# A change to a kernel

A Trainium2 kernel in Tile for eight cores. Each change is traced through the code before it is run; then its result is given, and at the end why.

## The inputs

From the reference program:

~~~python
kernel_name = 'mk_decoder_postln_d1_seqx_r8_d5aff5'
~~~

The reference program's inputs, by name, type and shape, before any split over the cores:

~~~text
x: bfloat16 [64, 64, 256]
ctx_2048: bfloat16 [64, 64, 256]
mask_1xSxS2_ff0: bfloat16 [1, 64, 64]
L0_attn_qkv: bfloat16 [256, 768]
L0_attn_o_proj: bfloat16 [256, 256]
L0_attn_gamma: bfloat16 [256]
L0_attn_beta: bfloat16 [256]
L0_xattn_Wq: bfloat16 [256, 2048]
L0_xattn_bq: bfloat16 [2048]
L0_xattn_Wk: bfloat16 [256, 512]
L0_xattn_bk: bfloat16 [512]
L0_xattn_Wv: bfloat16 [256, 512]
L0_xattn_bv: bfloat16 [512]
L0_xattn_Wo: bfloat16 [2048, 256]
L0_xattn_qn_w: bfloat16 [128]
L0_xattn_kn_w: bfloat16 [128]
L0_ffn_gate_w: bfloat16 [64, 256]
L0_ffn_gu_w: bfloat16 [64, 128, 256]
L0_ffn_dp_w: bfloat16 [64, 256, 64]
L0_ffn_sh_gate_w: bfloat16 [64, 256]
L0_ffn_sh_up_w: bfloat16 [64, 256]
L0_ffn_sh_down_w: bfloat16 [256, 64]
L0_ffn_sh_gate1_w: bfloat16 [1, 256]
~~~

## The kernel

This version passes the check below.

~~~python
import math
from contextlib import ExitStack
import concourse.bass as bass
from concourse import mybir
from concourse.kernels.custom_comms.mesh import tile_mesh_allgather_device
F32 = mybir.dt.float32
BF = mybir.dt.bfloat16
ALU = mybir.AluOpType
AF = mybir.ActivationFunctionType
AX = mybir.AxisListType
GROUPS = [list(range(8))]
SH = ("core_a", "core_b", "hbm")
NT = 4
def input_shard_spec():
    return {
        "x": (SH, None, None),
        "ctx_2048": (SH, None, None),
        "L0_ffn_gu_w": (None, SH, None),
        "L0_ffn_dp_w": (None, SH, None),
    }
def interleave(*gens):
    gens = list(gens)
    while gens:
        for g in list(gens):
            if next(g, "end") == "end":
                gens.remove(g)
def skewed(gens, skew):
    live = dict(enumerate(gens))
    step = 0
    while live:
        for t in list(live):
            if step >= t * skew and next(live[t], "end") == "end":
                del live[t]
        step += 1
def kernel(tc, ins, outs):
    nc = tc.nc
    out = outs[0]
    V, S, G, T = nc.vector, nc.scalar, nc.gpsimd, nc.tensor
    with ExitStack() as st:
        sb = st.enter_context(tc.sbuf_pool(name="const", bufs=1))
        wk = st.enter_context(tc.sbuf_pool(name="work", bufs=2))
        w4 = st.enter_context(tc.sbuf_pool(name="work4", bufs=4))
        w1 = st.enter_context(tc.sbuf_pool(name="work1", bufs=1))
        wb = st.enter_context(tc.sbuf_pool(name="big", bufs=12))
        wm = st.enter_context(tc.sbuf_pool(name="mid", bufs=6))
        psT = st.enter_context(tc.psum_pool(name="psT", bufs=2))
        psA = st.enter_context(tc.psum_pool(name="psA", bufs=5))
        psG = psA
        psO = st.enter_context(tc.psum_pool(name="psO", bufs=1))
        S.preload_act_table_set("natural_log_exp_and_others")
        def load(name, shape, src, eng=None, dt=BF):
            t = sb.tile(shape, dt, name=name)
            (eng or nc.sync).dma_start(out=t[:], in_=src)
            return t
        xf = ins["x"].rearrange("b s h -> (b s) h")
        x_sb = load("x_sb", [128, NT, 256], xf.rearrange("(t p) h -> p t h", p=128))
        rows = sb.tile([6, 128], BF, name="rows")
        S.dma_start(out=rows[0:2, :], in_=ins["L0_attn_gamma"].rearrange("(k p) -> k p", p=128))
        S.dma_start(out=rows[2:4, :], in_=ins["L0_attn_beta"].rearrange("(k p) -> k p", p=128))
        qkv = load("qkv", [128, 2, 768], ins["L0_attn_qkv"].rearrange("(k p) n -> p k n", p=128))
        ctx = load("ctx", [128, NT, 256], ins["ctx_2048"].rearrange("b s h -> (b s) h").rearrange("(t p) h -> p t h", p=128))
        rows2 = sb.tile([4, 128], BF, name="rows2")
        S.dma_start(out=rows2[0:1, :], in_=ins["L0_xattn_qn_w"][:].unsqueeze(0))
        S.dma_start(out=rows2[1:2, :], in_=ins["L0_xattn_kn_w"][:].unsqueeze(0))
        S.dma_start(out=rows2[2:4, :], in_=ins["L0_ffn_sh_gate1_w"].rearrange("o (k p) -> (o k) p", p=128))
        Wk = load("Wk", [128, 2, 512], ins["L0_xattn_Wk"].rearrange("(k p) n -> p k n", p=128))
        brow = sb.tile([128, 3072], BF, name="brow")
        V.memset(brow[:], 0.0)
        G.dma_start(out=brow[0:1, 2048:2560], in_=ins["L0_xattn_bk"][:].unsqueeze(0))
        G.dma_start(out=brow[0:1, 2560:3072], in_=ins["L0_xattn_bv"][:].unsqueeze(0))
        G.dma_start(out=brow[0:1, 0:2048], in_=ins["L0_xattn_bq"][:].unsqueeze(0))
        msk = sb.tile([128, 64], BF, name="msk")
        for i in range(2):
            G.dma_start(out=msk[i * 64:(i + 1) * 64, :], in_=ins["mask_1xSxS2_ff0"][0])
        Wv = load("Wv", [128, 2, 512], ins["L0_xattn_Wv"].rearrange("(k p) n -> p k n", p=128))
        wo1 = load("wo1", [128, 2, 256], ins["L0_attn_o_proj"].rearrange("(k p) n -> p k n", p=128))
        gun = wb.tile([128, 8, 256], BF, name="gun", tag="b")
        dpn = wb.tile([128, 32, 64], BF, name="dpn", tag="b")
        gv = ins["L0_ffn_gu_w"].rearrange("e (q j) h -> j e q h", j=2)
        for j in range(2):
            nc.sync.dma_start(out=gun[j * 64:(j + 1) * 64, :, :], in_=gv[j])
        Wq = w1.tile([128, 2, 2048], BF, name="Wq", tag="wqe")
        nc.sync.dma_start(out=Wq[:], in_=ins["L0_xattn_Wq"].rearrange("(k p) n -> p k n", p=128))
        for j in range(2):
            nc.sync.dma_start(out=dpn[j * 64:(j + 1) * 64, :, :], in_=ins["L0_ffn_dp_w"][:, :, :])
        Wo = load("Wo", [128, 16, 256], ins["L0_xattn_Wo"].rearrange("(k p) n -> p k n", p=128))
        gwn = load("gwn", [64, 256], ins["L0_ffn_gate_w"][:, :])
        shn = sb.tile([128, 256], BF, name="shn")
        nc.sync.dma_start(out=shn[0:64, :], in_=ins["L0_ffn_sh_gate_w"][:, :])
        nc.sync.dma_start(out=shn[64:128, :], in_=ins["L0_ffn_sh_up_w"][:, :])
        shd = load("shd", [128, 2, 64], ins["L0_ffn_sh_down_w"].rearrange("(k p) i -> p k i", k=2))
        ident = sb.tile([128, 128], BF, name="ident")
        G.memset(ident[:], 0.0)
        G.affine_select(out=ident[:], in_=ident[:], compare_op=ALU.not_equal, fill=1.0, base=0,
                        pattern=[[-1, 128]], channel_multiplier=1)
        cm = sb.tile([128, 128], F32, name="cm")
        G.memset(cm[:], 0.0)
        G.affine_select(out=cm[:], in_=cm[:], compare_op=ALU.is_ge, fill=-1e30, base=0,
                        pattern=[[-1, 128]], channel_multiplier=1)
        G.affine_select(out=cm[:, 0:64], in_=cm[:, 0:64], compare_op=ALU.is_ge, fill=-1e30, base=63,
                        pattern=[[0, 64]], channel_multiplier=-1)
        ones = sb.tile([128, 1], BF, name="ones")
        V.memset(ones[:], 1.0)
        orow = sb.tile([128, 128], BF, name="orow")
        V.memset(orow[:], 1.0)
        e5 = sb.tile([128, 1], F32, name="e5")
        V.memset(e5[:], 1e-5)
        e6 = sb.tile([128, 1], F32, name="e6")
        V.memset(e6[:], 1e-6)
        lsc = sb.tile([128, 1], F32, name="lsc")
        V.memset(lsc[:], -0.5 * math.log(128.0))
        def rstd_of(dst, var, eps, scale=1.0, bias2=None):
            S.activation(dst, var, AF.Ln, bias=eps[:], scale=scale)
            if bias2 is None:
                S.activation(dst, dst, AF.Exp, scale=-0.5)
            else:
                S.activation(dst, dst, AF.Exp, scale=-0.5, bias=bias2[:])
        def ln_stats(y):
            stt = w4.tile([128, 6], F32, name="bnst")
            V.bn_stats(out=stt[:], in_=y)
            mv = w4.tile([128, 2], F32, name="bnmv")
            V.bn_aggr(out=mv[:], in_=stt[:])
            rs = w4.tile([128, 1], F32, name="bnrs")
            rstd_of(rs[:], mv[:, 1:2], e5)
            return mv, rs
        def ln_apply(eng, dst, y, mv, rs):
            eng.tensor_scalar(out=dst, in0=y, scalar1=mv[:, 0:1], scalar2=rs[:], op0=ALU.subtract, op1=ALU.mult)
        tpp = psT.tile([128, 6], BF, name="tp")
        T.transpose(tpp[:], rows[:], ident[0:6, 0:6])
        prA = sb.tile([128, 6], F32, name="prA")
        V.tensor_copy(out=prA[:, 0:4], in_=tpp[:, 0:4])
        gam = [prA[:, k:k + 1] for k in range(2)]
        bet = [prA[:, 2 + k:3 + k] for k in range(2)]
        xnT = sb.tile([128, 2, 512], BF, name="xnT")
        for t in range(NT):
            xn = wk.tile([128, 256], BF, name="xn")
            mv, rs = ln_stats(x_sb[:, t, :])
            ln_apply(V, xn[:], x_sb[:, t, :], mv, rs)
            tp = psT.tile([128, 2, 128], BF, name="tp")
            for k in range(2):
                T.transpose(tp[:, k, :], xn[:, k * 128:(k + 1) * 128], ident[:])
            for k in range(2):
                V.tensor_scalar(out=xnT[:, k, t * 128:(t + 1) * 128], in0=tp[:, k, :], scalar1=gam[k],
                                scalar2=bet[k], op0=ALU.mult, op1=ALU.add)
        x2x = wb.tile([128, NT, 256], F32, name="x2x", tag="b")
        G.tensor_tensor(out=x2x[:], in0=x_sb[:], in1=x_sb[:], op=ALU.add)
        qk1 = wb.tile([128, 4, 512], BF, name="qk1", tag="b")
        for m in range(4):
            ps = psA.tile([128, 512], F32, name="mm", tag="mm")
            for k in range(2):
                T.matmul(ps[:], lhsT=qkv[:, k, m * 128:(m + 1) * 128], rhs=xnT[:, k, :], start=k == 0, stop=k == 1)
            S.copy(qk1[:, m, :], ps[:])
        v1 = sb.tile([128, NT, 256], BF, name="v1")
        for t2 in range(2):
            ps = psA.tile([128, 512], F32, name="mm", tag="mm")
            for u in range(2):
                t = t2 * 2 + u
                for k in range(2):
                    T.matmul(ps[:, u * 256:(u + 1) * 256], lhsT=xnT[:, k, t * 128:(t + 1) * 128],
                             rhs=qkv[:, k, 512:768], start=k == 0, stop=k == 1)
            S.copy(v1[:, t2 * 2:t2 * 2 + 2, :].rearrange("p t n -> p (t n)"), ps[:])
        x1f = sb.tile([128, NT, 256], F32, name="x1f")
        x1 = sb.tile([128, NT, 256], BF, name="x1")
        x2 = sb.tile([128, NT, 256], F32, name="x2")
        x2T = sb.tile([128, 2, 512], BF, name="x2T")
        WT = sb.tile([128, 512], BF, name="WT")
        sg = sb.tile([128, NT], F32, name="sg")
        def self_tile(t):
            ts = slice(t * 128, (t + 1) * 128)
            sps = psA.tile([128, 128], F32, name="mm", tag="mm")
            for k in range(2):
                T.matmul(sps[:], lhsT=qk1[:, k, ts], rhs=qk1[:, 2 + k, ts], start=k == 0, stop=k == 1)
            ssb = wk.tile([128, 128], F32, name="ssb")
            V.scalar_tensor_tensor(out=ssb[:], in0=sps[:], scalar=1.0 / 16, in1=cm[:], op0=ALU.mult, op1=ALU.add)
            mx = w4.tile([128, 1], F32, name="mx1")
            V.tensor_reduce(out=mx[:], in_=ssb[:], axis=AX.X, op=ALU.max, negate=True)
            yield
            p1 = wk.tile([128, 128], BF, name="p1")
            sm = w4.tile([128, 1], F32, name="sm1")
            S.activation(p1[:], ssb[:], AF.Exp, bias=mx[:], accum_out=sm[:])
            V.reciprocal(out=sm[:], in_=sm[:])
            tp = psT.tile([128, 128], BF, name="tp")
            T.transpose(tp[:], p1[:], ident[:])
            pT = wk.tile([128, 128], BF, name="pT1")
            V.tensor_copy(out=pT[:], in_=tp[:])
            yield
            aps = psA.tile([128, 2, 128], F32, name="mm", tag="mm")
            for k in range(2):
                T.matmul(aps[:, k, :], lhsT=v1[:, t, k * 128:(k + 1) * 128], rhs=pT[:], start=True, stop=True)
            aT = wk.tile([128, 2, 128], BF, name="aT1")
            S.copy(aT[:], aps[:])
            yield
            ops = psA.tile([128, 256], F32, name="mm", tag="mm")
            for k in range(2):
                T.matmul(ops[:], lhsT=aT[:, k, :], rhs=wo1[:, k, :], start=k == 0, stop=k == 1)
            y = w4.tile([128, 256], F32, name="y")
            V.scalar_tensor_tensor(out=y[:], in0=ops[:], scalar=sm[:], in1=x2x[:, t, :], op0=ALU.mult, op1=ALU.add)
            mv, rs = ln_stats(y[:])
            ln_apply(V, x1[:, t, :], y[:], mv, rs)
            ln_apply(G, x1f[:, t, :], y[:], mv, rs)
            yield
        interleave(*[self_tile(t) for t in range(NT)])
        tpp = psT.tile([128, 4], BF, name="tp")
        T.transpose(tpp[:], rows2[:], ident[0:4, 0:4])
        prB = sb.tile([128, 4], F32, name="prB")
        V.tensor_copy(out=prB[:], in_=tpp[:])
        wqk = sb.tile([128, 1], F32, name="wqk")
        V.tensor_tensor(out=wqk[:], in0=prB[:, 0:1], in1=prB[:, 1:2], op=ALU.mult)
        gul = wb.tile([128, 2, 8, 128], BF, name="gul", tag="b")
        for k in range(2):
            tp = psT.tile([128, 8, 128], BF, name="tp")
            for q in range(8):
                T.transpose(tp[:, q, :], gun[:, q, k * 128:(k + 1) * 128], ident[:])
            S.copy(gul[:, k], tp[:])
        dpl = wb.tile([128, 32, 32], BF, name="dpl", tag="b")
        for j in range(2):
            js = slice(j * 64, (j + 1) * 64)
            G.tensor_copy(out=dpl[js], in_=dpn[js].rearrange("p h (q j) -> p j q h", j=2)[:, j])
        guT = sb.tile([128, 8, 2048], BF, name="guT")
        tile_mesh_allgather_device(tc, guT[:], gul[:].rearrange("p k q e -> p (k q e)"), "R p f -> S p R f",
                                   replica_groups=GROUPS)
        dpT = sb.tile([128, 8, 1024], BF, name="dpT")
        tile_mesh_allgather_device(tc, dpT[:], dpl[:].rearrange("p q h -> p (q h)"), "R p f -> S p R f",
                                   replica_groups=GROUPS)
        guv = guT[:].rearrange("p r (k q e) -> p r k q e", k=2, q=8)
        dpv = dpT[:].rearrange("p r (q h) -> p q r h", q=32)
        ctxT = sb.tile([128, 2, 512], BF, name="ctxT")
        kT = sb.tile([128, 4, 512], BF, name="kT")
        v2 = sb.tile([128, NT, 512], BF, name="v2")
        def kv_tile(t):
            ts = slice(t * 128, (t + 1) * 128)
            tp = psT.tile([128, 2, 128], BF, name="tp")
            for k in range(2):
                T.transpose(tp[:, k, :], ctx[:, t, k * 128:(k + 1) * 128], ident[:])
            V.tensor_copy(out=ctxT[:, :, ts], in_=tp[:])
            yield
            ps = psA.tile([128, 4, 128], F32, name="mm", tag="mm")
            psf = ps[:].rearrange("p k d -> p (k d)")
            T.matmul(psf, lhsT=orow[:], rhs=brow[:, 2048:2560], start=True, stop=False)
            for k in range(2):
                T.matmul(psf, lhsT=ctxT[:, k, ts], rhs=Wk[:, k, :], start=False, stop=k == 1)
            ksq = wk.tile([128, 4, 128], BF, name="ksq")
            S.activation(ksq[:], ps[:], AF.Square)
            kss = w4.tile([128, 4], F32, name="kss")
            V.tensor_reduce(out=kss[:], in_=ksq[:], axis=AX.X, op=ALU.add)
            rstd_of(kss[:], kss[:], e6, 1.0 / 128, lsc)
            kn = wk.tile([128, 4, 128], BF, name="kn")
            V.tensor_tensor(out=kn[:], in0=ps[:], in1=kss[:].unsqueeze(2).to_broadcast([128, 4, 128]), op=ALU.mult)
            yield
            tp = psT.tile([128, 4, 128], BF, name="tp")
            for k in range(4):
                T.transpose(tp[:, k, :], kn[:, k, :], ident[:])
            S.activation(kT[:, :, ts], tp[:], AF.Copy, scale=wqk[:])
            ps = psA.tile([128, 512], F32, name="mm", tag="mm")
            T.matmul(ps[:], lhsT=orow[:], rhs=brow[:, 2560:3072], start=True, stop=False)
            for k in range(2):
                T.matmul(ps[:], lhsT=ctxT[:, k, ts], rhs=Wv[:, k, :], start=False, stop=k == 1)
            S.copy(v2[:, t, :], ps[:])
            yield
        interleave(*[kv_tile(t) for t in range(NT)])
        gwT = sb.tile([128, 2, 65], BF, name="gwT")
        tp = psT.tile([128, 2, 64], BF, name="tp")
        for k in range(2):
            T.transpose(tp[:, k, :], gwn[:, k * 128:(k + 1) * 128], ident[0:64, 0:64])
        V.tensor_copy(out=gwT[:, :, 0:64], in_=tp[:])
        V.tensor_copy(out=gwT[:, :, 64], in_=prB[:, 2:4])
        shT = sb.tile([128, 2, 128], BF, name="shT")
        tp = psT.tile([128, 2, 128], BF, name="tp")
        for k in range(2):
            T.transpose(tp[:, k, :], shn[:, k * 128:(k + 1) * 128], ident[:])
        V.tensor_copy(out=shT[:], in_=tp[:])
        sps = psT.tile([64, 2, 128], BF, name="tp")
        for k in range(2):
            T.transpose(sps[:, k, :], shd[:, k, :], ident[:])
        sdT = sb.tile([64, 2, 128], BF, name="sdT")
        V.tensor_copy(out=sdT[:], in_=sps[:])
        def cross_tile(t):
            tp = psT.tile([128, 2, 128], BF, name="tp")
            for k in range(2):
                T.transpose(tp[:, k, :], x1[:, t, k * 128:(k + 1) * 128], ident[:])
            x1T = wk.tile([128, 2, 128], BF, name="x1T")
            V.tensor_copy(out=x1T[:], in_=tp[:])
            yield
            qT = wb.tile([128, 2, 16, 64], BF, name="qT", tag="b")
            sq = wb.tile([128, 2, 16, 64], BF, name="sq", tag="b")
            for g in range(4):
                ps = psA.tile([128, 4, 128], F32, name="mm", tag="mm")
                for h in range(4):
                    hh = slice((g * 4 + h) * 128, (g * 4 + h + 1) * 128)
                    T.matmul(ps[:, h, :], lhsT=brow[:, hh], rhs=orow[:], start=True, stop=False)
                    for k in range(2):
                        T.matmul(ps[:, h, :], lhsT=Wq[:, k, hh], rhs=x1T[:, k, :], start=False, stop=k == 1)
                qs = qT[:, :, g * 4:(g + 1) * 4, :]
                S.copy(qs.rearrange("p b h s -> p h b s"), ps[:].rearrange("p h (b s) -> p h b s", b=2))
                G.tensor_tensor(out=sq[:, :, g * 4:(g + 1) * 4, :], in0=qs, in1=qs, op=ALU.mult)
                if g % 2:
                    yield
            ss = psA.tile([128, 8, 2], F32, name="mm", tag="mm")
            for j in range(8):
                for b in range(2):
                    T.matmul(ss[:, j, b:b + 1], lhsT=sq[:, b, 2 * j:2 * j + 2, :].rearrange("p h s -> p (h s)"),
                             rhs=ones[:], start=True, stop=True)
            rq = w4.tile([128, 16], F32, name="rq")
            rstd_of(rq[:], ss[:].rearrange("p j b -> p (j b)"), e6, 1.0 / 128)
            yield
            s2 = wb.tile([128, 16, 64], F32, name="s2", tag="b")
            for hf in range(2):
                ps = psA.tile([128, 8, 64], F32, name="mm", tag="mm")
                for jj in range(4):
                    j = hf * 4 + jj
                    for b in range(2):
                        T.matmul(ps[:, jj * 2 + b, :],
                                 lhsT=qT[:, b, 2 * j:2 * j + 2, :].rearrange("p h s -> p (h s)"),
                                 rhs=kT[:, j // 2, t * 128 + b * 64:t * 128 + b * 64 + 64], start=True, stop=True)
                h8 = slice(hf * 8, hf * 8 + 8)
                V.tensor_tensor(out=s2[:, h8, :], in0=ps[:],
                                in1=rq[:, h8].unsqueeze(2).to_broadcast([128, 8, 64]), op=ALU.mult)
                G.tensor_tensor(out=s2[:, h8, :], in0=s2[:, h8, :],
                                in1=msk[:].unsqueeze(1).to_broadcast([128, 8, 64]), op=ALU.add)
            yield
            mx = w4.tile([128, 16], F32, name="mx2")
            p = wm.tile([128, 16, 64], BF, name="p2", tag="m")
            sm = w4.tile([128, 16], F32, name="sm2")
            pT = wm.tile([128, 8, 128], BF, name="pT2", tag="m")
            for hf in range(2):
                h8 = slice(hf * 8, hf * 8 + 8)
                V.tensor_reduce(out=mx[:, h8], in_=s2[:, h8, :], axis=AX.X, op=ALU.max)
                V.tensor_tensor(out=s2[:, h8, :], in0=s2[:, h8, :],
                                in1=mx[:, h8].unsqueeze(2).to_broadcast([128, 8, 64]), op=ALU.subtract)
                S.activation(p[:, h8, :], s2[:, h8, :], AF.Exp)
            yield
            for hf in range(2):
                h8 = slice(hf * 8, hf * 8 + 8)
                V.tensor_reduce(out=sm[:, h8], in_=p[:, h8, :], axis=AX.X, op=ALU.add)
                V.reciprocal(out=sm[:, h8], in_=sm[:, h8])
                G.tensor_tensor(out=p[:, h8, :], in0=p[:, h8, :],
                                in1=sm[:, h8].unsqueeze(2).to_broadcast([128, 8, 64]), op=ALU.mult)
            yield
            for hf in range(2):
                tp = psT.tile([128, 4, 128], BF, name="tp")
                for jj in range(4):
                    j = hf * 4 + jj
                    T.transpose(tp[:, jj, :], p[:, 2 * j:2 * j + 2, :].rearrange("p b e -> p (b e)"), ident[:])
                S.copy(pT[:, hf * 4:hf * 4 + 4, :], tp[:])
            yield
            aT = wb.tile([128, 16, 128], BF, name="aT2", tag="b")
            for kp in range(2):
                pss = [psA.tile([128, 2, 256], F32, name="mm", tag="mm") for b in range(2)]
                for kk in range(2):
                    kv = kp * 2 + kk
                    for b in range(2):
                        T.matmul(pss[b][:, kk, :], lhsT=v2[b * 64:b * 64 + 64, t, kv * 128:(kv + 1) * 128],
                                 rhs=pT[b * 64:b * 64 + 64, 2 * kv:2 * kv + 2, :].rearrange("p j c -> p (j c)"),
                                 start=True, stop=True)
                for b in range(2):
                    o = aT[:, kp * 8:kp * 8 + 8, b * 64:b * 64 + 64]
                    i = pss[b][:].rearrange("p k (h s) -> p (k h) s", s=64)
                    S.copy(o, i)
            yield
            ops = psA.tile([128, 256], F32, name="mm", tag="mm")
            for h in range(16):
                T.matmul(ops[:], lhsT=aT[:, h, :], rhs=Wo[:, h, :], start=h == 0, stop=h == 15)
            y = w4.tile([128, 256], F32, name="y")
            V.tensor_tensor(out=y[:], in0=ops[:], in1=x1f[:, t, :], op=ALU.add)
            mv, rs = ln_stats(y[:])
            x2b = wk.tile([128, 256], BF, name="x2b")
            ln_apply(V, x2b[:], y[:], mv, rs)
            ln_apply(G, x2[:, t, :], y[:], mv, rs)
            yield
            ts = slice(t * 128, (t + 1) * 128)
            tp = psT.tile([128, 2, 128], BF, name="tp")
            for k in range(2):
                T.transpose(tp[:, k, :], x2b[:, k * 128:(k + 1) * 128], ident[:])
            V.tensor_copy(out=x2T[:, :, ts], in_=tp[:])
            lps = psA.tile([128, 65], F32, name="mm", tag="mm")
            for k in range(2):
                T.matmul(lps[:], lhsT=x2T[:, k, ts], rhs=gwT[:, k, :], start=k == 0, stop=k == 1)
            lg = wk.tile([128, 65], F32, name="lg")
            V.tensor_copy(out=lg[:], in_=lps[:])
            yield
            m8 = w4.tile([128, 8], F32, name="m8")
            V.max(out=m8[:], in_=lg[:, 0:64])
            zap = wk.tile([128, 64], F32, name="zap")
            V.match_replace(out=zap[:], in_to_replace=m8[:], in_values=lg[:, 0:64], imm_value=-1e30)
            V.tensor_tensor(out=zap[:], in0=zap[:], in1=lg[:, 0:64], op=ALU.not_equal)
            nm = w4.tile([128, 1], F32, name="nm")
            V.tensor_scalar(out=nm[:], in0=m8[:, 0:1], scalar1=-1.0, scalar2=None, op0=ALU.mult)
            e8 = w4.tile([128, 8], F32, name="e8")
            s8 = w4.tile([128, 1], F32, name="s8")
            S.activation(e8[:], m8[:], AF.Exp, bias=nm[:], accum_out=s8[:])
            V.reciprocal(out=s8[:], in_=s8[:])
            ee = wk.tile([128, 64], F32, name="ee")
            S.activation(ee[:], lg[:, 0:64], AF.Exp, bias=nm[:])
            w = wk.tile([128, 2, 64], BF, name="w")
            for j in range(2):
                V.scalar_tensor_tensor(out=w[:, j, :], in0=ee[:], scalar=s8[:], in1=zap[:], op0=ALU.mult, op1=ALU.mult)
            sgt = sg[:, t:t + 1]
            V.tensor_scalar(out=sgt, in0=lg[:, 64:65], scalar1=-80.0, scalar2=None, op0=ALU.max)
            S.activation(sgt, sgt, AF.Exp, scale=-1.0)
            V.tensor_scalar(out=sgt, in0=sgt, scalar1=1.0, scalar2=None, op0=ALU.add)
            V.reciprocal(out=sgt, in_=sgt)
            yield
            tp = psT.tile([128, 128], BF, name="tp")
            T.transpose(tp[:], w[:].rearrange("p j e -> p (j e)"), ident[:])
            V.tensor_copy(out=WT[:, ts], in_=tp[:])
            yield
        outv = out.rearrange("b s h -> (b s) h").rearrange("(r t p) h -> p r t h", r=8, t=NT)
        def moe_half(hf):
            hs = slice(hf * 256, (hf + 1) * 256)
            gus = psG.tile([64, 2, 256], F32, name="gu", tag="mm")
            for g in range(2):
                for k in range(2):
                    T.matmul(gus[:, g, :], lhsT=shT[:, k, g * 64:(g + 1) * 64], rhs=x2T[:, k, hs],
                             start=k == 0, stop=k == 1)
            ssl = wk.tile([64, 256], BF, name="ssl")
            S.activation(ssl[:], gus[:, 0, :], AF.Silu)
            sit = wk.tile([64, 256], BF, name="sit")
            V.tensor_tensor(out=sit[:], in0=gus[:, 1, :], in1=ssl[:], op=ALU.mult)
            ysh = w1.tile([128, 2, 256], F32, name="ysh")
            ps = psG.tile([128, 2, 256], F32, name="gu", tag="mm")
            for u in range(2):
                T.matmul(ps[:, u, :], lhsT=sit[:, u * 128:(u + 1) * 128], rhs=sdT[:].rearrange("p k h -> p (k h)"),
                         start=True, stop=True)
            for u in range(2):
                V.scalar_tensor_tensor(out=ysh[:, u, :], in0=ps[:, u, :], scalar=sg[:, hf * 2 + u:hf * 2 + u + 1],
                                       in1=x2[:, hf * 2 + u, :], op0=ALU.mult, op1=ALU.add)
            ops = psO.tile([128, 2, 8, 32], F32, name="mo")
            for q in range(32):
                gu = psG.tile([128, 2, 256], F32, name="gu", tag="mm")
                for g in range(2):
                    for k in range(2):
                        T.matmul(gu[:, g, :], lhsT=guv[:, g * 4 + q // 8, k, q % 8, :], rhs=x2T[:, k, hs],
                                 start=k == 0, stop=k == 1)
                sl = w4.tile([128, 256], BF, name="sl")
                S.activation(sl[:], gu[:, 0, :], AF.Silu)
                sw = w4.tile([128, 256], BF, name="sw")
                V.tensor_tensor(out=sw[:], in0=sl[:], in1=WT[:, hs], op=ALU.mult)
                it = w4.tile([128, 256], BF, name="it")
                V.tensor_tensor(out=it[:], in0=gu[:, 1, :], in1=sw[:], op=ALU.mult)
                for u in range(2):
                    T.matmul(ops[:, u], lhsT=it[:, u * 128:(u + 1) * 128], rhs=dpv[:, q],
                             start=q == 0 and u == 0, stop=q == 31, skip_group_check=True)
            ob = w1.tile([128, 2, 256], BF, name=f"ob{hf}")
            for u in range(2):
                y = w4.tile([128, 256], F32, name="y")
                V.tensor_tensor(out=y[:], in0=ops[:, u].rearrange("p r h -> p (r h)"), in1=ysh[:, u, :], op=ALU.add)
                mv, rs = ln_stats(y[:])
                ln_apply(V, ob[:, u, :], y[:], mv, rs)
            every = w1.tile([128, 8, 2, 256], BF, name="every", tag="wqe")
            tile_mesh_allgather_device(tc, every[:].rearrange("p r t h -> p r (t h)"),
                                       ob[:].rearrange("p t h -> p (t h)"), "R p f -> S p R f",
                                       replica_groups=GROUPS)
            for u in range(2):
                nc.sync.dma_start(out=outv[:, :, hf * 2 + u, :], in_=every[:, :, u, :])
        skewed([cross_tile(t) for t in range(NT)], 4)
        for hf in range(2):
            moe_half(hf)
~~~

## The check

Each version is built for the chip and then run in the instruction-level simulator with its race detector on. The run must end, and the outputs must be finite and agree with the reference within bounds. A version can fail by a data race, a semaphore race, a deadlock, NaN or inf, wrong values, a read of memory that it has not written, or a refusal by the build. The simulator fills memory that was never written with NaN and refuses most reads of bytes that still belong to an earlier tile. Tile gives a tile its slot at its first write; tiles of one tag take their slots in the order in which the code first writes them, while other ready work may be reordered; a deadlock over slots is found when the kernel is built.

## Change 1, to the kernel above

~~~diff
--- before.py
+++ after.py
@@ -5,6 +5,7 @@
 from concourse.kernels.custom_comms.mesh import tile_mesh_allgather_device
 F32 = mybir.dt.float32
 BF = mybir.dt.bfloat16
+I32 = mybir.dt.int32
 ALU = mybir.AluOpType
 AF = mybir.ActivationFunctionType
 AX = mybir.AxisListType
@@ -24,7 +25,7 @@
         for g in list(gens):
             if next(g, "end") == "end":
                 gens.remove(g)
-def skewed(gens, skew):
+def lock(*gens, skew=0):
     live = dict(enumerate(gens))
     step = 0
     while live:
@@ -32,6 +33,18 @@
             if step >= t * skew and next(live[t], "end") == "end":
                 del live[t]
         step += 1
+        yield
+def chain(*gens):
+    for g in gens:
+        yield from g
+def run(main, *fillers):
+    for _ in main:
+        for g, n in fillers:
+            for _ in range(n):
+                next(g, None)
+    for g, _ in fillers:
+        for _ in g:
+            pass
 def kernel(tc, ins, outs):
     nc = tc.nc
     out = outs[0]
@@ -44,8 +57,8 @@
         wb = st.enter_context(tc.sbuf_pool(name="big", bufs=12))
         wm = st.enter_context(tc.sbuf_pool(name="mid", bufs=6))
         psT = st.enter_context(tc.psum_pool(name="psT", bufs=2))
-        psA = st.enter_context(tc.psum_pool(name="psA", bufs=5))
-        psG = psA
+        psA = st.enter_context(tc.psum_pool(name="psA", bufs=3))
+        psG = st.enter_context(tc.psum_pool(name="psG", bufs=2))
         psO = st.enter_context(tc.psum_pool(name="psO", bufs=1))
         S.preload_act_table_set("natural_log_exp_and_others")
         def load(name, shape, src, eng=None, dt=BF):
@@ -123,6 +136,19 @@
             rs = w4.tile([128, 1], F32, name="bnrs")
             rstd_of(rs[:], mv[:, 1:2], e5)
             return mv, rs
+        def rsqrt(x, n):
+            xs = w4.tile([128, n], F32, name="nwx")
+            V.tensor_scalar(out=xs[:], in0=x[:], scalar1=-0.5, scalar2=None, op0=ALU.mult)
+            y = w4.tile([128, n], F32, name="nwy")
+            yi = y[:].bitcast(I32)
+            V.tensor_scalar(out=yi, in0=x[:].bitcast(I32), scalar1=1, scalar2=None, op0=ALU.logical_shift_right)
+            V.tensor_scalar(out=yi, in0=yi, scalar1=-1, scalar2=0x5F3759DF, op0=ALU.mult, op1=ALU.add)
+            for _ in range(3):
+                a = w4.tile([128, n], F32, name="nwa")
+                V.tensor_tensor(out=a[:], in0=y[:], in1=y[:], op=ALU.mult)
+                V.tensor_tensor(out=a[:], in0=a[:], in1=xs[:], op=ALU.mult)
+                V.scalar_tensor_tensor(out=y[:], in0=a[:], scalar=1.5, in1=y[:], op0=ALU.add, op1=ALU.mult)
+            return y
         def ln_apply(eng, dst, y, mv, rs):
             eng.tensor_scalar(out=dst, in0=y, scalar1=mv[:, 0:1], scalar2=rs[:], op0=ALU.subtract, op1=ALU.mult)
         tpp = psT.tile([128, 6], BF, name="tp")
@@ -132,33 +158,40 @@
         gam = [prA[:, k:k + 1] for k in range(2)]
         bet = [prA[:, 2 + k:3 + k] for k in range(2)]
         xnT = sb.tile([128, 2, 512], BF, name="xnT")
-        for t in range(NT):
+        x2x = wb.tile([128, NT, 256], F32, name="x2x", tag="b")
+        qk1 = wb.tile([128, 4, 512], BF, name="qk1", tag="b")
+        v1 = sb.tile([128, NT, 256], BF, name="v1")
+        def self_pre(t):
             xn = wk.tile([128, 256], BF, name="xn")
             mv, rs = ln_stats(x_sb[:, t, :])
             ln_apply(V, xn[:], x_sb[:, t, :], mv, rs)
+            G.tensor_tensor(out=x2x[:, t, :], in0=x_sb[:, t, :], in1=x_sb[:, t, :], op=ALU.add)
+            yield
             tp = psT.tile([128, 2, 128], BF, name="tp")
             for k in range(2):
                 T.transpose(tp[:, k, :], xn[:, k * 128:(k + 1) * 128], ident[:])
             for k in range(2):
                 V.tensor_scalar(out=xnT[:, k, t * 128:(t + 1) * 128], in0=tp[:, k, :], scalar1=gam[k],
                                 scalar2=bet[k], op0=ALU.mult, op1=ALU.add)
-        x2x = wb.tile([128, NT, 256], F32, name="x2x", tag="b")
-        G.tensor_tensor(out=x2x[:], in0=x_sb[:], in1=x_sb[:], op=ALU.add)
-        qk1 = wb.tile([128, 4, 512], BF, name="qk1", tag="b")
-        for m in range(4):
-            ps = psA.tile([128, 512], F32, name="mm", tag="mm")
-            for k in range(2):
-                T.matmul(ps[:], lhsT=qkv[:, k, m * 128:(m + 1) * 128], rhs=xnT[:, k, :], start=k == 0, stop=k == 1)
-            S.copy(qk1[:, m, :], ps[:])
-        v1 = sb.tile([128, NT, 256], BF, name="v1")
-        for t2 in range(2):
-            ps = psA.tile([128, 512], F32, name="mm", tag="mm")
+            yield
+        def self_proj(P):
+            cs = slice(P * 256, P * 256 + 256)
+            for m in range(2):
+                ps = psA.tile([128, 2, 256], F32, name="mm", tag="mm")
+                for n in range(2):
+                    for k in range(2):
+                        T.matmul(ps[:, n, :], lhsT=qkv[:, k, (m * 2 + n) * 128:(m * 2 + n + 1) * 128],
+                                 rhs=xnT[:, k, cs], start=k == 0, stop=k == 1)
+                S.copy(qk1[:, 2 * m:2 * m + 2, cs], ps[:])
+            yield
+            ps = psA.tile([128, 2, 256], F32, name="mm", tag="mm")
             for u in range(2):
-                t = t2 * 2 + u
+                t = P * 2 + u
                 for k in range(2):
-                    T.matmul(ps[:, u * 256:(u + 1) * 256], lhsT=xnT[:, k, t * 128:(t + 1) * 128],
+                    T.matmul(ps[:, u, :], lhsT=xnT[:, k, t * 128:(t + 1) * 128],
                              rhs=qkv[:, k, 512:768], start=k == 0, stop=k == 1)
-            S.copy(v1[:, t2 * 2:t2 * 2 + 2, :].rearrange("p t n -> p (t n)"), ps[:])
+            S.copy(v1[:, P * 2:P * 2 + 2, :], ps[:])
+            yield
         x1f = sb.tile([128, NT, 256], F32, name="x1f")
         x1 = sb.tile([128, NT, 256], BF, name="x1")
         x2 = sb.tile([128, NT, 256], F32, name="x2")
@@ -199,29 +232,32 @@
             ln_apply(V, x1[:, t, :], y[:], mv, rs)
             ln_apply(G, x1f[:, t, :], y[:], mv, rs)
             yield
-        interleave(*[self_tile(t) for t in range(NT)])
         tpp = psT.tile([128, 4], BF, name="tp")
         T.transpose(tpp[:], rows2[:], ident[0:4, 0:4])
         prB = sb.tile([128, 4], F32, name="prB")
         V.tensor_copy(out=prB[:], in_=tpp[:])
         wqk = sb.tile([128, 1], F32, name="wqk")
         V.tensor_tensor(out=wqk[:], in0=prB[:, 0:1], in1=prB[:, 1:2], op=ALU.mult)
-        gul = wb.tile([128, 2, 8, 128], BF, name="gul", tag="b")
-        for k in range(2):
-            tp = psT.tile([128, 8, 128], BF, name="tp")
-            for q in range(8):
-                T.transpose(tp[:, q, :], gun[:, q, k * 128:(k + 1) * 128], ident[:])
-            S.copy(gul[:, k], tp[:])
-        dpl = wb.tile([128, 32, 32], BF, name="dpl", tag="b")
-        for j in range(2):
-            js = slice(j * 64, (j + 1) * 64)
-            G.tensor_copy(out=dpl[js], in_=dpn[js].rearrange("p h (q j) -> p j q h", j=2)[:, j])
         guT = sb.tile([128, 8, 2048], BF, name="guT")
-        tile_mesh_allgather_device(tc, guT[:], gul[:].rearrange("p k q e -> p (k q e)"), "R p f -> S p R f",
-                                   replica_groups=GROUPS)
         dpT = sb.tile([128, 8, 1024], BF, name="dpT")
-        tile_mesh_allgather_device(tc, dpT[:], dpl[:].rearrange("p q h -> p (q h)"), "R p f -> S p R f",
-                                   replica_groups=GROUPS)
+        def expert_weights():
+            gul = wb.tile([128, 2, 8, 128], BF, name="gul", tag="b")
+            for k in range(2):
+                for h in range(2):
+                    tp = psT.tile([128, 4, 128], BF, name="tp")
+                    for q in range(4):
+                        T.transpose(tp[:, q, :], gun[:, h * 4 + q, k * 128:(k + 1) * 128], ident[:])
+                    S.copy(gul[:, k, h * 4:h * 4 + 4], tp[:])
+                    yield
+            tile_mesh_allgather_device(tc, guT[:], gul[:].rearrange("p k q e -> p (k q e)"), "R p f -> S p R f",
+                                       replica_groups=GROUPS)
+            dpl = wb.tile([128, 32, 32], BF, name="dpl", tag="b")
+            for j in range(2):
+                js = slice(j * 64, (j + 1) * 64)
+                G.tensor_copy(out=dpl[js], in_=dpn[js].rearrange("p h (q j) -> p j q h", j=2)[:, j])
+            tile_mesh_allgather_device(tc, dpT[:], dpl[:].rearrange("p q h -> p (q h)"), "R p f -> S p R f",
+                                       replica_groups=GROUPS)
+            yield
         guv = guT[:].rearrange("p r (k q e) -> p r k q e", k=2, q=8)
         dpv = dpT[:].rearrange("p r (q h) -> p q r h", q=32)
         ctxT = sb.tile([128, 2, 512], BF, name="ctxT")
@@ -234,7 +270,7 @@
                 T.transpose(tp[:, k, :], ctx[:, t, k * 128:(k + 1) * 128], ident[:])
             V.tensor_copy(out=ctxT[:, :, ts], in_=tp[:])
             yield
-            ps = psA.tile([128, 4, 128], F32, name="mm", tag="mm")
+            ps = psG.tile([128, 4, 128], F32, name="gu", tag="gu")
             psf = ps[:].rearrange("p k d -> p (k d)")
             T.matmul(psf, lhsT=orow[:], rhs=brow[:, 2048:2560], start=True, stop=False)
             for k in range(2):
@@ -251,29 +287,30 @@
             for k in range(4):
                 T.transpose(tp[:, k, :], kn[:, k, :], ident[:])
             S.activation(kT[:, :, ts], tp[:], AF.Copy, scale=wqk[:])
-            ps = psA.tile([128, 512], F32, name="mm", tag="mm")
+            ps = psG.tile([128, 512], F32, name="gu", tag="gu")
             T.matmul(ps[:], lhsT=orow[:], rhs=brow[:, 2560:3072], start=True, stop=False)
             for k in range(2):
                 T.matmul(ps[:], lhsT=ctxT[:, k, ts], rhs=Wv[:, k, :], start=False, stop=k == 1)
             S.copy(v2[:, t, :], ps[:])
             yield
-        interleave(*[kv_tile(t) for t in range(NT)])
         gwT = sb.tile([128, 2, 65], BF, name="gwT")
-        tp = psT.tile([128, 2, 64], BF, name="tp")
-        for k in range(2):
-            T.transpose(tp[:, k, :], gwn[:, k * 128:(k + 1) * 128], ident[0:64, 0:64])
-        V.tensor_copy(out=gwT[:, :, 0:64], in_=tp[:])
-        V.tensor_copy(out=gwT[:, :, 64], in_=prB[:, 2:4])
         shT = sb.tile([128, 2, 128], BF, name="shT")
-        tp = psT.tile([128, 2, 128], BF, name="tp")
-        for k in range(2):
-            T.transpose(tp[:, k, :], shn[:, k * 128:(k + 1) * 128], ident[:])
-        V.tensor_copy(out=shT[:], in_=tp[:])
-        sps = psT.tile([64, 2, 128], BF, name="tp")
-        for k in range(2):
-            T.transpose(sps[:, k, :], shd[:, k, :], ident[:])
         sdT = sb.tile([64, 2, 128], BF, name="sdT")
-        V.tensor_copy(out=sdT[:], in_=sps[:])
+        def small_weights():
+            tp = psT.tile([128, 2, 64], BF, name="tp")
+            for k in range(2):
+                T.transpose(tp[:, k, :], gwn[:, k * 128:(k + 1) * 128], ident[0:64, 0:64])
+            V.tensor_copy(out=gwT[:, :, 0:64], in_=tp[:])
+            V.tensor_copy(out=gwT[:, :, 64], in_=prB[:, 2:4])
+            tp = psT.tile([128, 2, 128], BF, name="tp")
+            for k in range(2):
+                T.transpose(tp[:, k, :], shn[:, k * 128:(k + 1) * 128], ident[:])
+            V.tensor_copy(out=shT[:], in_=tp[:])
+            sps = psT.tile([64, 2, 128], BF, name="tp")
+            for k in range(2):
+                T.transpose(sps[:, k, :], shd[:, k, :], ident[:])
+            V.tensor_copy(out=sdT[:], in_=sps[:])
+            yield
         def cross_tile(t):
             tp = psT.tile([128, 2, 128], BF, name="tp")
             for k in range(2):
@@ -405,34 +442,53 @@
             V.tensor_copy(out=WT[:, ts], in_=tp[:])
             yield
         outv = out.rearrange("b s h -> (b s) h").rearrange("(r t p) h -> p r t h", r=8, t=NT)
-        def moe_half(hf):
+        grp = {"kind": None, "prev": [], "cur": []}
+        def act(kind, *a, **kw):
+            i = S.activation(*a, **kw).ins
+            if kind != grp["kind"]:
+                grp["kind"], grp["prev"], grp["cur"] = kind, grp["cur"], []
+            grp["cur"].append(i)
+            for p in grp["prev"]:
+                tc.add_manual_dep(i, p.name, mybir.DependencyInfo(mybir.DependencyClass.NoSync,
+                                                                  mybir.DependencyReason.DATA), reason="act table group")
+        halves = [{}, {}]
+        def gu_tile(hf, n, shape=(128, 2, 256)):
+            if hf and n % 5 > 1:
+                return psA.tile(list(shape), F32, name="gu", tag="mm")
+            return psG.tile(list(shape), F32, name="gu", tag="gu")
+        def moe_shared(hf):
             hs = slice(hf * 256, (hf + 1) * 256)
-            gus = psG.tile([64, 2, 256], F32, name="gu", tag="mm")
+            gus = psG.tile([64, 2, 256], F32, name="gu", tag="gu")
             for g in range(2):
                 for k in range(2):
                     T.matmul(gus[:, g, :], lhsT=shT[:, k, g * 64:(g + 1) * 64], rhs=x2T[:, k, hs],
                              start=k == 0, stop=k == 1)
             ssl = wk.tile([64, 256], BF, name="ssl")
-            S.activation(ssl[:], gus[:, 0, :], AF.Silu)
+            act("S", ssl[:], gus[:, 0, :], AF.Silu)
             sit = wk.tile([64, 256], BF, name="sit")
             V.tensor_tensor(out=sit[:], in0=gus[:, 1, :], in1=ssl[:], op=ALU.mult)
-            ysh = w1.tile([128, 2, 256], F32, name="ysh")
-            ps = psG.tile([128, 2, 256], F32, name="gu", tag="mm")
+            ysh = w1.tile([128, 2, 256], F32, name=f"ysh{hf}")
+            ps = psG.tile([128, 2, 256], F32, name="gu", tag="gu")
             for u in range(2):
                 T.matmul(ps[:, u, :], lhsT=sit[:, u * 128:(u + 1) * 128], rhs=sdT[:].rearrange("p k h -> p (k h)"),
                          start=True, stop=True)
             for u in range(2):
                 V.scalar_tensor_tensor(out=ysh[:, u, :], in0=ps[:, u, :], scalar=sg[:, hf * 2 + u:hf * 2 + u + 1],
                                        in1=x2[:, hf * 2 + u, :], op0=ALU.mult, op1=ALU.add)
+            halves[hf]["ysh"] = ysh
+            yield
+        def moe_experts(hf):
+            hs = slice(hf * 256, (hf + 1) * 256)
             ops = psO.tile([128, 2, 8, 32], F32, name="mo")
+            halves[hf]["ops"] = ops
             for q in range(32):
-                gu = psG.tile([128, 2, 256], F32, name="gu", tag="mm")
+                gu = gu_tile(hf, q)
                 for g in range(2):
                     for k in range(2):
                         T.matmul(gu[:, g, :], lhsT=guv[:, g * 4 + q // 8, k, q % 8, :], rhs=x2T[:, k, hs],
                                  start=k == 0, stop=k == 1)
                 sl = w4.tile([128, 256], BF, name="sl")
-                S.activation(sl[:], gu[:, 0, :], AF.Silu)
+                act("S", sl[:], gu[:, 0, :], AF.Silu)
                 sw = w4.tile([128, 256], BF, name="sw")
                 V.tensor_tensor(out=sw[:], in0=sl[:], in1=WT[:, hs], op=ALU.mult)
                 it = w4.tile([128, 256], BF, name="it")
@@ -440,18 +496,54 @@
                 for u in range(2):
                     T.matmul(ops[:, u], lhsT=it[:, u * 128:(u + 1) * 128], rhs=dpv[:, q],
                              start=q == 0 and u == 0, stop=q == 31, skip_group_check=True)
+                yield
+        def moe_out(hf):
+            ops, ysh = halves[hf]["ops"], halves[hf]["ysh"]
             ob = w1.tile([128, 2, 256], BF, name=f"ob{hf}")
+            ys = []
+            var = w4.tile([128, 2], F32, name="fvar")
             for u in range(2):
                 y = w4.tile([128, 256], F32, name="y")
                 V.tensor_tensor(out=y[:], in0=ops[:, u].rearrange("p r h -> p (r h)"), in1=ysh[:, u, :], op=ALU.add)
-                mv, rs = ln_stats(y[:])
-                ln_apply(V, ob[:, u, :], y[:], mv, rs)
+                stt = w4.tile([128, 6], F32, name="bnst")
+                V.bn_stats(out=stt[:], in_=y[:])
+                mv = w4.tile([128, 2], F32, name="bnmv")
+                V.bn_aggr(out=mv[:], in_=stt[:])
+                V.tensor_scalar(out=var[:, u:u + 1], in0=mv[:, 1:2], scalar1=1e-5, scalar2=None, op0=ALU.add)
+                ys.append((y, mv))
+            rs = rsqrt(var, 2)
+            for u in range(2):
+                y, mv = ys[u]
+                ln_apply(V, ob[:, u, :], y[:], mv, rs[:, u:u + 1])
             every = w1.tile([128, 8, 2, 256], BF, name="every", tag="wqe")
             tile_mesh_allgather_device(tc, every[:].rearrange("p r t h -> p r (t h)"),
                                        ob[:].rearrange("p t h -> p (t h)"), "R p f -> S p R f",
                                        replica_groups=GROUPS)
             for u in range(2):
                 nc.sync.dma_start(out=outv[:, :, hf * 2 + u, :], in_=every[:, :, u, :])
-        skewed([cross_tile(t) for t in range(NT)], 4)
-        for hf in range(2):
-            moe_half(hf)
+            yield
+        pairs = [(0, 1), (2, 3)]
+        def front(P):
+            a, b = pairs[P]
+            yield from lock(self_pre(a), self_pre(b))
+            yield from self_proj(P)
+            yield from lock(self_tile(a), self_tile(b))
+        def kvs(P):
+            a, b = pairs[P]
+            yield from lock(kv_tile(a), kv_tile(b))
+        run(front(0), (chain(kvs(0), expert_weights(), small_weights()), 1))
+        run(lock(cross_tile(0), cross_tile(1), skew=1), (chain(front(1), kvs(1)), 1))
+        cross1 = lock(cross_tile(2), cross_tile(3), skew=1)
+        moe0 = chain(moe_shared(0), moe_experts(0))
+        run(cross1, (moe0, 3))
+        for _ in chain(moe_shared(1)):
+            pass
+        m1 = moe_experts(1)
+        for _ in range(2):
+            next(m1)
+        for _ in moe_out(0):
+            pass
+        for _ in m1:
+            pass
+        for _ in moe_out(1):
+            pass
~~~

### Trace

1. Hunks in order.
   - `I32` is added. `skewed` becomes the generator `lock`; `chain` and `run` are new.
   - PSUM: `psA` goes from 5 to 3, and `psG` becomes its own pool of 2.
   - `rsqrt` is new, with tags `nwx`, `nwy`, `nwa` in `w4`.
   - The layer-norm, projection and x2x loops become `self_pre(t)` and `self_proj(P)`.
   - The gather preparation becomes `expert_weights`, with transposes in groups of 4.
   - `kv_tile` takes its two matmul tiles from `psG`, tag `gu`. `small_weights` becomes a generator.
   - `moe_half` is split into `moe_shared`, `moe_experts`, `moe_out`. `act`, `halves` and `gu_tile` are new, and `ysh` becomes `ysh0`/`ysh1`.
   - The driver at the end is new.

2. PSUM space. 2 (`psT`) + 3 (`psA`) + 2 (`psG`) + 1 (`psO`) = 8 banks, all there are. `[128, 2, 256]` F32 is 2048 bytes, one bank. It fits.

3. SBUF space, in bytes per partition, small tiles padded to 32.
   - `const`: guT 32768, dpT 16384, Wo 8192, brow 6144, and the rest total about 107936.
   - `big`: 12 × 4096 = 49152, giving 157088. `mid`: 6 × 2048 = 12288, giving 169376.
   - `work1`: the `wqe` slot 8192, two `ysh` 4096, two `ob` 2048 = 14336, giving 183712.
   - `work`: 7200 × 2 = 14400, giving 198112.
   - `work4`: 3072 + 128 for `fvar`, `nwx`, `nwy`, `nwa` = 3200, × 4 = 12800, giving 210912.
   - The Trainium skill's SBUF page gives about 208 KiB usable, 212992. About 2,000 bytes remain. The gather helper's own needs are not printed. The printed tiles fit.

4. Projection indices. `lhsT=qkv[:, k, (m * 2 + n) * 128:...]` for m = 0, 1 and n = 0, 1 covers blocks 0 to 3, copied to `qk1[:, 2 * m:2 * m + 2, cs]`, so block i lands at qk1 index i. For P = 0, `cs` is 0:256, the tokens of tiles 0 and 1, both finished by `lock(self_pre(a), self_pre(b))`. `v1` gets t = 0, 1, then 2, 3. The two accumulation groups in one bank are issued one after the other, each complete before the next `start`, so the second clear loses no sum. The indices hold.

5. Generators. `lock` with skew 0 advances both members; with skew 1 the second starts a step later, and the deletion walks `list(live)`. `run` advances fillers and then drains them: `for _ in g: pass`. So by the end of the first run front(0), kvs(0), both weight gathers and `small_weights` are all traced. Nothing is dropped.

6. Who writes before the first read?
   - Cross tiles 0, 1 read x1, x1f for t = 0, 1 (front(0)) and kT, v2 for t = 0, 1 (kvs(0)): first run.
   - Cross tiles 2, 3 read what front(1) and kvs(1) write: second run, drained.
   - `moe_shared(0)` reads x2T columns 0:256, `sg[:, 0:2]` and `x2[:, 0:2]`, written by cross 0, 1; shT and sdT come from `small_weights`.
   - `moe_experts(0)` reads WT 0:256, guT, dpT: written. Half 1 is traced after cross1 ends.
   - `prB` and `wqk` are now traced ahead of the first run, before `kv_tile` uses `wqk` and `small_weights` uses `prB`.

   Every read named here has an earlier writer.

7. Slots of tag `b` (12). First writes: gun, dpn, x2x, qk1, then gul, dpl; then two cross tiles with qT, sq, s2, aT each. x2x and qk1 now live until `self_tile(3)`, during cross 0, 1. At most x2x, qk1, gul, dpl and 8 cross tiles are live, 12; gun and dpn end with the gather preparation. `self_tile` takes no `b` slot, so x2x and qk1 can always be released. No cycle.

8. Other pools. With pairs, `xn`, `ssb`, `pT1`, `aT1`, `kn`, `x1T`, `x2b`, `lg`, `w` live across a yield in two copies at most, and `work` has 2. `sm1`, `rq`, `mx2`, `sm2` need two of 4. Each `psT` and `psG` tile is read out inside its own segment. `pss` takes two `psA` tiles at once, of 3, and earlier ones have their copies already traced. In `moe_out`, two `y` and two `bnmv` are live, of 4. These close.

9. Does `psO`, with one slot, deadlock? `m1 = moe_experts(1)` is advanced twice before `moe_out(0)`. Trip q = 0 holds `T.matmul(ops[:, u], ...)`, the first write of ops(1), while ops(0) is still to be read by the later `V.tensor_tensor(out=y[:], in0=ops[:, u]...)`.
   - That read needs ops(0), finished by moe0, plus ysh0 and a `y` slot. None of these comes from m1.
   - The two advanced trips hold gu (both `psG`: 0 % 5 and 1 % 5 are below 2), sl, sw, it. `moe_out(0)` takes none of those tags.
   - ops(1) has no slot until its first write, so that matmul stays unscheduled while other ready work proceeds, including the gu matmul of q = 1 and the reads of ops(0). The release follows those reads, and ops(1) then gets the bank.
   - A strictly in-order trace would block here: the PE stuck at the ops(1) matmul, VectorE behind `it` of q = 1. The stated rule allows ready work to move, so that order is not forced.

   No cycle, and no overwrite of ops(0).

10. `gu_tile(1, n)`: n = 2, 3, 4 go to psA tag `mm`, n = 5, 6 to psG, and n = 31 (31 % 5 = 1) to psG. All cross users of psA are traced earlier and release theirs. Closed.

11. `act` is only called with "S", so `prev` stays empty and no manual dependency is added. Silu beside Exp costs table switches; the Trainium skill's ScalarE page says a back-end pass puts a load before every activation that needs one. No value changes.

12. `rsqrt(var, 2)`. `var` has columns 0 and 1 both written, epsilon added. The shift by 1 on int32 bits is a raw-bit operation, exact. The next instruction, mult by -1 and add 0x5F3759DF, is arithmetic; the Trainium skill's VectorE page says integers are converted to fp32, exact only below 2^24. Is the rounding harmful? Values near 2^30 round by up to about 64 units, a relative error near 1e-5 in the seed. The seed's own error is a few percent, and three trips of y(1.5 - 0.5xy²) bring it to fp32 level. `(a + 1.5) * y` with `xs = -0.5x` is that formula. The operands are SBUF, 4-byte. The result is correct.

13. `every` reuses the `wqe` slot after Wq's last read in cross 3, which is traced before `moe_out(0)`; every(1) waits for the output DMAs of every(0). The gathers keep one order on all cores: gu, dp, half 0, half 1.

14. Weighing. No fault was met. The riskiest new access is the write of ops(1) into the single `psO` slot ahead of the traced reads of ops(0). It closes because `V.tensor_tensor(out=y[:], in0=ops[:, u]...)` depends on nothing in the two advanced trips. Remaining doubt is the scheduler's handling of that slot and the roughly 2,000 bytes of SBUF left. The forecast is that the version passes.

Verdict before the run: it passes the check (chance of passing: 80 in 100).

### Result

The version passed the check.

## Why change 1 passed

A near version read memory that it had not written, or went out of bounds:

~~~text
concourse.bass_interp.WorkerFailure: Worker process crashed during simulation: 1 (exit code 1), 2 (exit code 1), 3 (exit code 1), 4 (exit code 1), 5 (exit code 1), 6 (exit code 1), 7 (exit code 1), 8 (exit code 1)
Worker 1 raised RuntimeError: Attempt to read data for sbuf tensor gwT_217 (id: 48) accessed memory that's uninitialized
(The other workers' errors are in this exception's `raised`, and on stderr.)
~~~

From that version to this one:

~~~diff
--- before.py
+++ after.py
@@ -532,6 +532,6 @@
             a, b = pairs[P]
             yield from lock(kv_tile(a), kv_tile(b))
-        run(front(0), (chain(kvs(0), expert_weights()), 1))
-        run(lock(cross_tile(0), cross_tile(1), skew=1), (chain(front(1), kvs(1), small_weights()), 1))
+        run(front(0), (chain(kvs(0), expert_weights(), small_weights()), 1))
+        run(lock(cross_tile(0), cross_tile(1), skew=1), (chain(front(1), kvs(1)), 1))
         cross1 = lock(cross_tile(2), cross_tile(3), skew=1)
         moe0 = chain(moe_shared(0), moe_experts(0))
~~~

The schedule could most easily have broken at the first read of `gwT`. Code rule: whatever a matmul reads of a buffer must have its write traced before that matmul. Turning the gate-weight block into `small_weights` makes its position depend on `run`.

In this version `run(front(0), (chain(kvs(0), expert_weights(), small_weights()), 1))` advances its chain ten times, once per yield of `front(0)`: four for `kvs(0)`, five for `expert_weights`, and the tenth runs the body of `small_weights`. Whatever were left would be drained by `for _ in g: pass`, all before any `cross_tile` starts. The copies into `gwT[:, :, 0:64]` and `gwT[:, :, 64]` therefore come before every matmul with `rhs=gwT[:, k, :]`.

The near version put `small_weights()` last in the second chain, advanced once per main step. `front(1)` yields 3 + 2 + 5 = 10 times and `kvs(1)` 4 times, so `small_weights` begins on the 15th advance. Main runs first in each step, and `cross_tile(0)` issues the `gwT` matmul in its 11th segment, at main step 11; `cross_tile(1)`, skewed by one, at step 12. No earlier write exists for those reads to depend on, which is what the message reports: `gwT_217` read while uninitialized.

The pass also fits the early `psO` tile: `moe_out(0)` needs nothing from the two advanced trips of `m1`.

The trace in hindsight. Steps 5 and 6 decided it: step 5 has `small_weights` traced by the end of the first run, and step 6 looks for an earlier writer of each read. No step that carries the verdict is false. Step 8 is loose without harm: `mx2` and `sm2` are first written and last read inside one segment, so they do not need two slots for crossing a yield, while `mx1`, which does cross one, is not named. Step 6 leaves a gap: it names `shT` and `sdT` but not `gwT`, read earlier, by `cross_tile`, and the buffer the near version lost. The recount agrees: 107936 bytes in `const`, 210912 in all, about 2,000 left, and a 64-unit rounding in `rsqrt`. Step 3 left the gather helper's needs open, since they are not printed; the build settles that everything fits. Step 14's doubt over the single `psO` slot is settled for the build and the simulator. No run on a chip is shown.

To carry over. When setup code becomes a generator driven beside its consumers, count the advances before its body runs against the consumer segment that first reads each buffer it writes, or check that it is drained first.
